# A change to a kernel

A Trainium2 kernel in raw Bass. Each change is traced through the code before it is run; then its result is given, and at the end why.

## The inputs

From the reference program:

~~~python
kernel_name = 'mk_sandwich_d1_jaxref_r2_9a5a61'
~~~

The reference program's inputs, by name, type and shape:

~~~text
L0_attn_x: float32 [2, 4096, 512]
L0_attn_w_qkv: float32 [1536, 512]
L0_attn_w_proj: float32 [512, 512]
L0_attn_b_proj: float32 [512]
L0_ffn_Wq: float32 [512, 512]
L0_ffn_Wk: float32 [512, 512]
L0_ffn_Wv: float32 [512, 512]
L0_ffn_Wqa: float32 [512, 64]
L0_ffn_Wqb: float32 [64, 512]
L0_ffn_Wka: float32 [512, 64]
L0_ffn_Wkb: float32 [64, 512]
L0_ffn_Wg1a: float32 [512, 16]
L0_ffn_Wg1b: float32 [16, 512]
L0_ffn_bg1: float32 [512]
L0_ffn_Wg2a: float32 [512, 16]
L0_ffn_Wg2b: float32 [16, 512]
L0_ffn_bg2: float32 [512]
L0_ffn_We: float32 [512, 4]
L0_ffn_Wga: float32 [512, 64]
L0_ffn_Wgb: float32 [64, 512]
L0_ffn_norm_w: float32 [64]
L0_ffn_Wo: float32 [512, 512]
~~~

## The kernel

This version passes the check below. Parts that the changes do not touch are left out, as marked.

~~~python
import concourse.bass as bass
from concourse import mybir
from contextlib import ExitStack
BATCH, SEQ, C = 2, 4096, 512
P = 128
KT = C // P
TILES = SEQ // P
GT = 4
GROUPS = TILES // GT
H1, D1 = 16, 32
H2, D2 = 8, 64
PAIRS = H2 // 2
# ... lines 13 to 21 left out
W_SCALE = 64.0
QZ_SCALE = 64.0
TINY = 1e-30
LS_SCALE = 16.0
S_SCALE = 8.0
REGION2 = 13056
ACT_SET_LN_EXP = 6
CONSTS = {}
# ... lines 30 to 37 left out
def sandwich_kernel(nc, x_d, wqkv_d, wproj_d, bproj_d, wb_d, wl_d, ws_d, wo_d, nw_d, consts_d, out_d):
    f32, f16 = mybir.dt.float32, mybir.dt.float16
    ALU = mybir.AluOpType
# ... lines 41 to 47 stand in the diff
    q_g = q_d.rearrange("(g t) p c -> g t p c", t=GT)
# ... lines 49 to 55 stand in the diff
        ws = sb("ws", 2, 5, C, dt=f16)
        wo = sb("wo", 2, KT, C, dt=f16)
        nw = sb("nw", 1)
        cst = sb("cst", N_CONSTS)
        zero_eps = sb("zero_eps", 1)
        eps_scaled = sb("eps_scaled", 1)
        ident16 = sb("ident16", P, dt=f16)
        def const(name):
            a, b = CONSTS[name]
            return cst[:, a:b]
# ... lines 66 to 72 stand in the diff
        kden = sb("kden", KT, P)
        region = sb("region", REGION)
        region2 = sb("region2", REGION2)
        cursor = [0, 0]
        def cut(*shape, own=0, dt=f32):
            n = 1
            for k in shape:
                n *= k
            words = n // 2 if dt == f16 else n
            a = (region, region2)[own][:, cursor[own]:cursor[own] + words]
            cursor[own] += words
            if dt == f16:
                a = a.bitcast(f16)
            if len(shape) == 1:
# ... lines 87 to 102 stand in the diff
        xnT, qz16 = cut(2, KT, P, dt=f16), cut(2, KT, P, dt=f16)
        logit_s, lowf = cut(4), cut(2, P)
        low = cut(4, P, dt=f16)
        gch = cut(3 * C)
        logsig = cut(3, C)
        ls16 = gch[:, 0:2 * C].bitcast(f16).rearrange("p (x a b) -> p x a b", x=2, a=2)
# ... lines 109 to 116 left out
        state = cut(PAIRS, PATHS, P, own=1)
        carry = cut(PAIRS, PATHS, D2, own=1)
        sil, x1 = cut(2, C, own=1), cut(2, C, own=1)
        loaded_at = cursor[1]
        xb, qb, ob = cut(2, C, own=1), cut(2, KT, P, own=1), cut(2, C, own=1)
# ... lines 122 to 133 stand in the diff
        osq = qz = og
        same_c, same_d = sb("same_c", P), sb("same_d", P, dt=f16)
        ones16 = sb("ones16", P, dt=f16)
        centred16, halves16 = sb("centred16", P, dt=f16), sb("halves16", 2, dt=f16)
        mb = sb("mb", NEXP, P)
        lab_i = sb("lab_i", P, dt=f16)
        z = sb("z", P)
        st = sb("st", 3, 6)
# ... lines 142 to 149 stand in the diff
        oms, oln, ors = sb("oms", H2), sb("oln", H2), sb("ors", H2)
        psum = ctx.enter_context(nc.psum_tensor("psum", [P, 8, 512], f32))
        bank = [psum[:, i, :] for i in range(8)]
        bank16 = [x.bitcast(f16) for x in bank]
        sems = {}
        def S(name):
            if name not in sems:
# ... lines 157 to 173 stand in the diff
                S(name)
        def cur(n):
            return n + 2
        def prev(n):
            return n + 1
        def loads(n, p):
            return (n - p) * 8 + 16
        def wait_alone(eng, sem, value):
            eng.wait_ge(sem, value)
            eng.nop(nofuse=True)
        def whole(ap):
            return ap.rearrange("p a b -> p (a b)")
        def batches(eng):
            return eng.Fori(0, BATCH)
# ... lines 188 to 195 stand in the diff
                    sp.dma_start(q_g[bass.ds(g, 1), t, :, :].rearrange("a p c -> (a p) c"),
                                 q4[:, t, :, :].rearrange("p a b -> p (a b)")).then_inc(S("q4_out"), 16)
            def load(j, p):
                sp.dma_start(xb[:, p, :], x_p[bass.ds(j, 1), p, :, :].rearrange("a p c -> (a p) c")).then_inc(S(f"xb{p}_in"), 16)
                sp.dma_start(qb[:, p, :, :].rearrange("p a b -> p (a b)"),
                             q_p[bass.ds(j, 1), p, :, :].rearrange("a p c -> (a p) c")).then_inc(S(f"qb{p}_in"), 16)
            def store(j, p):
                wait_alone(sp, S("out_ok"), cur(j * 2 + p))
# ... lines 204 to 222 stand in the diff
                for p in range(2):
                    load(j0, p)
                with sp.Fori(b * (TILES // 2) + 1, b * (TILES // 2) + TILES // 2) as j:
                    for p in range(2):
                        wait_alone(sp, S("x1_ok"), j * 2 + p)
                        wait_alone(sp, S("qz_ok"), j * 2 + p)
                        load(j, p)
                        store(j - 1, p)
            for p in range(2):
                wait_alone(sp, S(f"out{p}"), BATCH * (TILES // 2 * 16) + 1)
        @block.tensor
        def _(pe):
            mm = nc.tensor.matmul
# ... lines 236 to 238 left out
            def mm3(out, lhs, rhs, start, stop):
                mm(out, lhs(0), rhs(0), start=start, stop=False)
                mm(out, lhs(0), rhs(1), start=False, stop=False)
                return mm(out, lhs(1), rhs(0), start=False, stop=stop)
            def den(n, p, back=False):
                pe.wait_ge(S(f"qb{p}_in"), loads(n, p))
                if back:
                    pe.wait_ge(S("on_ok"), prev(n - 1))
                else:
                    pe.wait_ge(S("out_ok"), n)
# ... lines 249 to 264 left out
            def xn_transpose(n):
                pe.wait_ge(S("xn_ok"), cur(n))
                for g in range(KT):
                    for part in range(2):
                        at = (part * KT + g) * P
# ... lines 270 to 297 left out
            def wide(n, where, w0, done):
                for g in range(KT):
                    last = mm3(bank[where], lambda x: xnT[:, x, g, :], lambda x: wb[:, x, g, w0:w0 + C], g == 0, g == KT - 1)
                last.then_inc(S(done), 1)
# ... lines 302 to 383 left out
            def og_transpose(n, ahead):
# ... lines 385 to 387 left out
                for g in range(KT):
                    for part in range(2):
                        at = (part * KT + g) * P
# ... lines 391 to 397 left out
            def step(n, p, front=True, back=True, ahead=True):
# ... lines 399 to 429 left out
                if ahead:
                    bc(n + 1)
                if back:
                    out_mm(m)
# ... lines 434 to 501 stand in the diff
                den(n0, 0)
                bc(n0, ahead=False)
                pe.wait_ge(S("mix_ok"), b * 2 + 2)
                step(n0, 0, back=False)
                with pe.Fori(b * TILES + 1, b * TILES + TILES - 1, 2) as n:
# ... lines 507 to 511 left out
        def _(act):
            ac = nc.scalar.activation
            act.add_instruction(mybir.InstLoadActFuncSet(name=nc.get_next_instruction_name(), act_func_set_id=ACT_SET_LN_EXP,
                                                         ins=[], outs=[]))
# ... lines 516 to 523 stand in the diff
                ac(lnv[:, k, :], mv[:, k, 1:2], ACT.Ln, bias=eps[:, :]).then_inc(S(f"lnv{k}_ok"), 1)
                act.wait_ge(S(f"lnv{k}_ok"), n + 1)
                ac(rstd[:, k, :], lnv[:, k, :], ACT.Exp, scale=-0.5).then_inc(S(f"rstd{k}"), 1)
            def to_cols(n, dst, where, k, done):
                act.wait_ge(S("tr_pe"), n * 4 + 2 + k)
                ac(dst.rearrange("p a b -> p (a b)"), bank[where], ACT.Copy).then_inc(S(done), 1)
# ... lines 530 to 533 left out
            def front_low(n):
                act.wait_ge(S("t_pe"), cur(n))
                act.wait_ge(S("q1_pe"), prev(n))
                ac(xnT.rearrange("p x a b -> p (x a b)"), bank16[7], ACT.Copy).then_inc(S("xnT_ok"), 1)
                act.wait_ge(S("low_pe"), cur(n))
                act.wait_ge(S("low_ok"), prev(n))
                ac(lowf[:, 0, :], bank[7][:, 0:P], ACT.Identity, bias=one_rows, scale=1.0 / (W_SCALE * S_SCALE))
                ac(lowf[:, 1, :], bank[7][:, P:2 * P], ACT.Copy, scale=1.0 / (W_SCALE * S_SCALE)).then_inc(S("low1_ok"), 1)
                ac(logit_s, bank[7][:, 2 * P:2 * P + NEXP], ACT.Copy, scale=1.0 / W_SCALE).then_inc(S("low0_ok"), 1)
                act.wait_ge(S("ldiff_ok"), n + 1)
                ac(lexp[:, :], ldiff[:, :], ACT.Exp, accum_out=lsum[:, :]).then_inc(S("lexp_ok"), 1)
            def front_gates(n, part):
                if part == 1:
                    act.wait_ge(S("abs_ok"), cur(n))
                    ac(gch, gch, ACT.Exp, scale=-1.0).then_inc(S("ex_ok"), 1)
# ... lines 549 to 554 left out
            def front_sig(n):
                act.wait_ge(S("ls_ok"), cur(n))
                ac(ls16[:, 0].rearrange("p a b -> p (a b)"), logsig[:, 0:2, :].rearrange("p a b -> p (a b)"), ACT.Copy,
                   scale=LS_SCALE).then_inc(S("lsh_ok"), 1)
# ... lines 559 to 575 left out
            def front_exs(n, p):
                act.wait_ge(S("sum_pe"), cur(n))
                act.wait_ge(S("state_ok"), prev(n))
                ac(exs[:, p, :, :, :].rearrange("p a b c -> p (a b c)"), bank[5][:, 0:PAIRS * 10], ACT.Exp,
                   scale=1.0 / LS_SCALE).then_inc(S("exs_ok"), 1)
# ... lines 581 to 604 left out
            def step(n, p, front=True, back=True):
# ... lines 606 to 627 left out
                    front_exps(n)
                    front_exs(n, p)
# ... lines 630 to 678 stand in the diff
                step(n0, 0, back=False)
                with act.Fori(b * TILES + 1, b * TILES + TILES - 1, 2) as n:
                    step(n, 1)
                    step(n + 1, 0)
                step(n0 + TILES - 1, 1)
                step(n0 + TILES, 0, front=False)
                for p in range(2):
                    wait_alone(act, S("out_ok"), cur(n0 + TILES - 2 + p))
# ... lines 687 to 689 left out
        def _(pool):
            for name in CREDITS["gpsimd"]:
                pool.sem_inc(S(name), 1)
            pool.wait_ge(S("setup"), 1)
            pool.nop(nofuse=True)
# ... lines 695 to 721 stand in the diff
                pool.wait_ge(S("state_ok"), cur(n))
                pool.wait_ge(S("inter_pe"), prev(n))
                for e in range(NEXP):
                    last = nc.gpsimd.tensor_tensor(qm[:, e, :, :], q2T, mb[:, e, :].unsqueeze(1).to_broadcast([P, PAIRS, P]), ALU.mult)
                last.then_inc(S("qm_ok"), 1)
            def back_am(n):
                pool.wait_ge(S("am2_ok"), cur(n))
                pool.wait_ge(S("am1_ok"), cur(n))
                nc.gpsimd.tensor_tensor(am1[:, :, :, :], am1[:, :, :, :], am2[:, :, :, :], ALU.add).then_inc(S("am_ok"), 1)
            def front_vm(n):
                pool.wait_ge(S("v_ok"), cur(n))
                pool.wait_ge(S("hm_ok"), cur(n))
                wait_alone(pool, S("u_pe"), prev(n))
                for e in range(NEXP):
                    last = nc.gpsimd.tensor_scalar(vm[:, e, :], v, m4[:, e:e + 1], 1.0, ALU.mult, ALU.mult)
                last.then_inc(S("vm_ok"), 1)
            def front_k2(n):
                pool.wait_ge(S("kfac_ok"), n + 1)
                nc.gpsimd.tensor_tensor(kd.rearrange("p (h d) -> p h d", h=H2), kd.rearrange("p (h d) -> p h d", h=H2),
                                        kfac[:, :].unsqueeze(2).to_broadcast([P, H2, D2]), ALU.mult).then_inc(S("kr_ok"), 1)
                pool.wait_ge(S("e2_ok"), cur(n))
                pool.wait_ge(S("kr_ok"), cur(n))
                nc.gpsimd.tensor_tensor(k2g, kd, em2, ALU.mult).then_inc(S("k2g_ok"), 1)
            def front_state(n):
                pool.wait_ge(S("decay_ok"), n + 1)
                pool.wait_ge(S("inter_pe"), prev(n))
                pool.wait_ge(S("carry_ok"), prev(n))
                pool.wait_ge(S("vm_ok"), cur(n))
                for odd, done in ((0, "state_half"), (1, "state_ok")):
# ... lines 751 to 753 left out
                    nc.gpsimd.tensor_tensor(state[h, :, :, h], carry[h, :, :, :],
                                            decay[h, :, :].unsqueeze(3).to_broadcast([D2, PAIRS, PATHS, D2]),
                                            ALU.mult).then_inc(S(done), 1)
            def step(n, p, front=True, back=True):
                if back:
                    back_qm(n - 1)
                    back_am(n - 1)
                if front:
# ... lines 762 to 771 stand in the diff
                    step(n, 1)
                    step(n + 1, 0)
                step(n0 + TILES - 1, 1)
                step(n0 + TILES, 0, front=False)
        @block.vector
        def _(dve):
# ... lines 778 to 780 left out
            ve.memset(zero_eps[:, :], EPS)
            ve.memset(eps_scaled[:, :], EPS * W_SCALE * W_SCALE)
            ve.memset(z[:, :], 0.0)
            ve.memset(exs[:, :, :, :, :], 1.0)
            ve.memset(mv[:, :, :], 1.0)
# ... lines 786 to 797 stand in the diff
            def heads(ap):
                return ap.rearrange("p (h d) -> p h d", h=H2)
            def wide(ap, n):
                return ap.unsqueeze(2).to_broadcast([ap.shape[0], ap.shape[1], n])
            def stats(n, k, src):
                ve.bn_stats(st[:, k, :], src).then_inc(S(f"st{k}_ok"), 1)
                wait_alone(dve, S(f"st{k}_ok"), n + 1)
                ve.bn_aggr(mv[:, k, :], st[:, k, :]).then_inc(S(f"mv{k}_ok"), 1)
            def normed(n, k, dst, src, done, value):
                dve.wait_ge(S(f"rstd{k}"), n + 1)
                ve.tensor_scalar(dst, src, mv[:, k, 0:1], rstd[:, k, :], ALU.subtract, ALU.mult).then_inc(S(done), 1)
                dve.wait_ge(S(done), value)
            def split(n, dst, src, high, done):
                ve.tensor_copy(dst[:, 0], src).then_inc(S(high), 1)
                dve.wait_ge(S(high), n + 1)
                ve.tensor_tensor(dst[:, 1], src, dst[:, 0], ALU.subtract).then_inc(S(done), 1)
            def front_y(n):
                dve.wait_ge(S("y_pe"), cur(n))
                ve.scalar_tensor_tensor(y, bank[6], 1.0 / (QZ_SCALE * W_SCALE), bproj[:, :], ALU.mult, ALU.add).then_inc(S("y_ok"), 1)
            def front_y_stats(n):
                dve.wait_ge(S("y_ok"), cur(n))
                stats(n, 0, y)
                dve.wait_ge(S("mv0_ok"), n + 1)
                ve.tensor_scalar(y, y, mv[:, 0, 0:1], None, ALU.subtract).then_inc(S("yc_ok"), 1)
            def front_residual(n, p):
                dve.wait_ge(S("yc_ok"), n + 1)
                dve.wait_ge(S("rstd0"), n + 1)
                dve.wait_ge(S(f"xb{p}_in"), loads(n, p))
# ... lines 826 to 832 stand in the diff
                dve.wait_ge(S("rstd1"), n + 1)
                dve.wait_ge(S("t_pe"), prev(n))
                ve.tensor_scalar(xn[:, 0], xc, rstd[:, 1, :], None, ALU.mult).then_inc(S("xnh_ok"), 1)
                dve.wait_ge(S("xnh_ok"), n + 1)
                ve.scalar_tensor_tensor(xn[:, 1], xc, rstd[:, 1, :], xn[:, 0], ALU.mult, ALU.subtract).then_inc(S("xn_ok"), 1)
            def back_masks(n):
                dve.wait_ge(S("a_pe"), n * 2 + 2)
                dve.wait_ge(S("o_pe"), prev(n))
# ... lines 841 to 843 left out
                last.then_inc(S("am1_ok"), 1)
            def back_masks2(n):
                dve.wait_ge(S("a_pe"), n * 2 + 3)
                dve.wait_ge(S("am_ok"), prev(n))
# ... lines 848 to 850 left out
                last.then_inc(S("am2_ok"), 1)
            def back_carry(n):
                dve.wait_ge(S("u_pe"), cur(n))
                dve.wait_ge(S("state_ok"), cur(n))
# ... lines 855 to 872 left out
                ve.tensor_tensor(low[up, 3, :], lowf[down, 1, :], low[down, 3, :], ALU.subtract).then_inc(S("low_ok"), 1)
# ... lines 874 to 884 left out
                ve.tensor_scalar(lab_i[:, :], ident, lab[:, :], None, ALU.mult).then_inc(S("labi_ok"), 1)
# ... lines 886 to 976 left out
                ve.tensor_tensor(ob[:, p, :], ob[:, p, :], x1[:, p, :], ALU.add).then_inc(S("out_ok"), 1)
            def step(n, p, front=True, back=True, ahead=True):
# ... lines 979 to 1018 left out
                    front_gated_q2(n)
                if back:
# ... lines 1021 to 1068 stand in the diff
                dve.wait_ge(S("carry_zero"), b + 1)
                dve.wait_ge(S("mix_f_ok"), b + 1)
                ve.tensor_scalar(flat(mix[:, 0]), flat(mix_f), W_SCALE, None, ALU.mult).then_inc(S("mix_ok"), 1)
                n0 = b * TILES
                ahead_z(n0)
                dve.wait_ge(S("mix_ok"), b * 2 + 1)
                ve.scalar_tensor_tensor(flat(mix[:, 1]), flat(mix_f), W_SCALE, flat(mix[:, 0]), ALU.mult, ALU.subtract).then_inc(S("mix_ok"), 1)
# ... lines 1076 to 1083 left out
def layouts(i):
# ... lines 1085 to 1096 left out
    for gate, (w, bias) in enumerate((("L0_ffn_Wg1b", "L0_ffn_bg1"), ("L0_ffn_Wg2b", "L0_ffn_bg2"))):
# ... lines 1098 to 1104 left out
    def put(name, value):
        lo, hi = CONSTS[name]
# ... lines 1107 to 1120 left out
    return {
        "x": np.ascontiguousarray(a["L0_attn_x"].reshape(BATCH * SEQ, C)),
        "wqkv": tiles(a["L0_attn_w_qkv"].T),
        "wproj": tiles(a["L0_attn_w_proj"].T),
        "bproj": np.ascontiguousarray(np.broadcast_to(a["L0_attn_b_proj"][None], (P, C))),
        "wb": tiles(np.concatenate([a["L0_ffn_Wq"], a["L0_ffn_Wk"], a["L0_ffn_Wv"]], 1)),
        "wl": tiles(low),
        "ws": second,
        "wo": tiles(a["L0_ffn_Wo"]),
        "nw": np.ascontiguousarray(np.tile(a["L0_ffn_norm_w"], 2)[:, None]),
# ... lines 1131 to 1143 left out
~~~

## The check

Each version is built for the chip and then run in the instruction-level simulator with its race detector on. The run must end, and the outputs must be finite and agree with the reference within bounds. A version can fail by a data race, a semaphore race, a deadlock, NaN or inf, wrong values, a read of memory that it has not written, or a refusal by the build. The simulator fills memory that was never written with NaN and refuses most reads of bytes that still belong to an earlier tile.

## Change 1, to the kernel above

~~~diff
--- before.py
+++ after.py
@@ -41,7 +41,7 @@
     ACT = mybir.ActivationFunctionType
     X = mybir.AxisListType.X
     q_d = nc.dram_tensor("q_cols", [BATCH * TILES, P, KT * P], f32, kind="Internal").ap()
-    x_g = x_d.rearrange("(g t p) c -> g p t c", p=P, t=GT)
+    x_t = x_d.rearrange("(n p) c -> n p c", p=P)
     x_p = x_d.rearrange("(j a p) c -> j a p c", p=P, a=2)
     out_p = out_d.rearrange("(j a p) c -> j a p c", p=P, a=2)
     q_p = q_d.rearrange("(j a) p c -> j a p c", a=2)
@@ -49,7 +49,7 @@
     with ExitStack() as ctx:
         def sb(name, *shape, dt=f32):
             return ctx.enter_context(nc.sbuf_tensor(name, [P, *shape], dt))
-        wqkv = sb("wqkv", 2, KT, 3 * C, dt=f16)
+        wqk = sb("wqk", 2, KT, 2 * C, dt=f16)
         bproj = sb("bproj", C)
         wb = sb("wb", 2, KT, 3 * C, dt=f16)
         wl = sb("wl", 2, KT, L_COLS, dt=f16)
@@ -66,7 +66,6 @@
         ident, causal, centred, halves = const("ident"), const("causal"), const("centred"), const("halves")
         blocks, score, one_rows = const("blocks"), const("score"), const("one_rows")
         sel_den = const("sel_den").rearrange("p (g m) -> p g m", g=KT)
-        CTXW = P + 1
         mix = sb("mix", 2, KT, C, dt=f16)
         sel_k = sb("sel_k", KT, P)
         rk = sb("rk", KT)
@@ -87,16 +86,19 @@
                 return a
             names = "abcd"[:len(shape)]
             return a.rearrange(f"p ({' '.join(names)}) -> p {' '.join(names)}", **dict(zip(names, shape)))
-        xn4 = cut(2, GT, C, dt=f16)
+        xn8 = cut(2 * GT, 2 * C, dt=f16)
         xT4 = cut(2, 2, KT, GT * P, dt=f16)
         q4 = cut(GT, KT, P)
-        kk, vv = cut(C), cut(KT, CTXW)
-        xf4 = cut(GT, C)
-        mix_f = xf4
-        ctx_sum, ctx_blk = cut(KT, CTXW), cut(KT, P)
+        xf = cut(C)
+        k16 = cut(2, C, dt=f16)
         assert cursor[0] <= REGION, cursor
-        cursor[0] = GT * C
-        w_in = cut(KT, 3 * C)
+        cursor[0] = 0
+        moment = cut(KT, C)
+        ctxT = cut(KT, P)
+        cursor[0] = 2 * GT * C
+        w_in = cut(KT, 2 * C)
+        cursor[0] = 2 * GT * C
+        mix_f = cut(KT, C)
         cursor[0] = 0
         y, xn = cut(C), cut(2, C, dt=f16)
         xc = y
@@ -122,12 +124,15 @@
         assert cursor[1] <= REGION2, cursor
         cursor[1] = loaded_at
         x4 = cut(GT, C, own=1)
+        kacc = cut(2, C, own=1)
+        assert cursor[1] <= REGION2, cursor
         cursor[1] = 0
         wb_in, wl_in, ws_in = cut(KT * 3 * C, own=1), cut(KT * L_COLS, own=1), cut(5 * C, own=1)
         assert cursor[1] <= loaded_at, cursor
         wo_in = mix.rearrange("p x a b -> p (x a b)").bitcast(f32)
         cursor[1] = 0
-        wproj = cut(KT, C, own=1)
+        wproj, wv = cut(KT, C, own=1), cut(KT, C, own=1)
+        ksum_c = sb("ksum_c", KT)
         decay = sb("decay", PAIRS, PATHS)
         exs = sb("exs", 2, PAIRS, PATHS, 2)
         og, og16, ogT = sb("og", C), sb("og16", 2, C, dt=f16), sb("ogT", 2, KT, P, dt=f16)
@@ -142,8 +147,9 @@
         mv = sb("mv", 3, 2)
         lnv = sb("lnv", 3, 1)
         rstd = sb("rstd", 3, 1)
-        lnv1, rstd1 = sb("lnv1", GT, 1), sb("rstd1", GT, 1)
-        st1, mv1 = sb("st1", GT, 6), sb("mv1", GT, 2)
+        lnv1, rstd1 = sb("lnv1", 1), sb("rstd1", 1)
+        st1, mv1 = sb("st1", 6), sb("mv1", 2)
+        ones = sb("ones", 1)
         lmax, ldiff, lexp, lsum, rr, rq = sb("lmax", 1), sb("ldiff", 4), sb("lexp", 4), sb("lsum", 1), sb("rr", 1), sb("rq", 1)
         lscore, lab, m4, hm = sb("lscore", 4), sb("lab", 1), sb("m4", 4), sb("hm", NEXP, 2, dt=f16)
         kmax, ksum, krec, kfac = sb("kmax", H2), sb("ksum", H2), sb("krec", H2), sb("kfac", H2)
@@ -157,17 +163,17 @@
                 sems[name] = ctx.enter_context(nc.semaphore(name))
             return sems[name]
         CREDITS = {
-            "scalar": ["xT4_full", "kv0_full", "kv1_full", "q_read",
+            "scalar": ["xT4_full", "kh_ok", "q_read",
                        "xnT_ok", "low1_ok", "low0_ok", "lexp_ok", "abs_ok", "ex_ok", "ln_ok", "sig_ok",
                        "v_ok", "ke_ok", "e1_ok", "e2_ok", "exs_ok", "q1T_ok", "k1T_ok", "q2T_ok", "k2T_ok",
                        "osq_ok", "ogT_ok"],
-            "vector": ["xn4_ok", "xf4_ok", "low_ok", "ctx_ok", "y_ok", "x1_ok", "xn_ok", "am1_ok", "am2_ok", "carry_ok", "labi_ok",
+            "vector": ["xn8_ok", "xf_ok", "kl_ok", "low_ok", "y_ok", "x1_ok", "xn_ok", "am1_ok", "am2_ok", "carry_ok", "labi_ok",
                        "same_ok", "mb_ok", "ls_ok", "lsl_ok", "sil_ok", "kd_ok", "k1g_ok", "q1g_ok", "q2g_ok",
                        "z_ok", "qz_ok", "on_ok", "og_ok", "obn_ok", "out_ok", "hm_ok"],
-            "tensor": ["xT4_pe", "q_pe", "kv_done", "ctx_tile_pe", "y_pe", "tr_pe", "a_pe", "t_pe", "u_pe", "low_pe",
+            "tensor": ["xT4_pe", "q_pe", "k_pe", "moment_pe", "y_pe", "tr_pe", "a_pe", "t_pe", "u_pe", "low_pe",
                        "inter_pe", "rx_pe", "g_pe", "o_pe", "k1_pe", "k2_pe", "q1_pe", "cum1_pe", "cum_pe", "sum_pe",
                        "den_pe", "og_pe", "bc_pe", "wo_pe", "v_pe"],
-            "gpsimd": ["qm_ok", "am_ok", "vm_ok", "kr_ok", "k2g_ok", "state_ok"],
+            "gpsimd": ["kacc_ok", "qm_ok", "am_ok", "vm_ok", "kr_ok", "k2g_ok", "state_ok"],
         }
         for names in CREDITS.values():
             for name in names:
@@ -188,8 +194,8 @@
         block = ctx.enter_context(nc.Block())
         @block.sync
         def _(sp):
-            def load_group(g):
-                sp.dma_start(x4, x_g[bass.ds(g, 1), :, :, :].rearrange("a p t c -> (a p) t c")).then_inc(S("x4_in"), 16)
+            def load_tile(u, slot):
+                sp.dma_start(x4[:, slot, :], x_t[bass.ds(u, 1), :, :].rearrange("a p c -> (a p) c")).then_inc(S(f"x4{slot}_in"), 16)
             def store_q(g):
                 wait_alone(sp, S("q_read"), g * KT + KT + 1)
                 for t in range(GT):
@@ -204,19 +210,20 @@
                 sp.dma_start(out_p[bass.ds(j, 1), p, :, :].rearrange("a p c -> (a p) c"), ob[:, p, :]).then_inc(S(f"out{p}"), 16)
             sp.dma_start(cst[:, :], consts_d).then_inc(S("consts_in"), 16)
             for k in range(KT):
-                sp.dma_start(w_in[:, k, :], wqkv_d[:, k, :]).then_inc(S(f"wqkv{k}_in"), 16)
+                sp.dma_start(w_in[:, k, :], wqkv_d[:, k, 0:2 * C]).then_inc(S(f"wqk{k}_in"), 16)
             for name in ("q4_out", "out0", "out1"):
                 sp.sem_inc(S(name), 1)
             with batches(sp) as b:
                 g0 = b * GROUPS
                 wait_alone(sp, S("x1_ok"), b * TILES + 1)
                 wait_alone(sp, S("qz_ok"), b * TILES + 1)
-                load_group(g0)
+                for t in range(GT):
+                    load_tile(g0 * GT + t, t)
                 with sp.Fori(b * GROUPS, b * GROUPS + GROUPS - 1) as g:
-                    wait_alone(sp, S("xf4_ok"), cur(g))
-                    load_group(g + 1)
+                    for t in range(GT):
+                        wait_alone(sp, S("xf_ok"), cur(g * GT + t))
+                        load_tile((g + 1) * GT + t, t)
                     store_q(g)
-                wait_alone(sp, S("xf4_ok"), cur(g0 + GROUPS - 1))
                 store_q(g0 + GROUPS - 1)
                 wait_alone(sp, S("q4_out"), (b + 1) * (16 * GT * GROUPS) + 1)
                 j0 = b * (TILES // 2)
@@ -434,68 +441,74 @@
                 if front:
                     half_sums(n)
             with batches(pe) as b:
-                def transpose4(g, t):
-                    if t == 0:
-                        pe.wait_ge(S("xn4_ok"), cur(g))
-                    pe.wait_ge(S("xT4_full"), g * GT + max(t, 1))
+                def transpose4(g, p, t):
+                    u = g * GT + t
+                    pe.wait_ge(S("xn8_ok"), cur(u))
+                    pe.wait_ge(S("xT4_full"), u)
                     for k in range(KT):
                         for part in range(2):
                             at = (part * KT + k) * P
-                            last = nc.tensor.transpose(bank16[t % 2][:, at:at + P], xn4[:, part, t, k * P:(k + 1) * P], ident16[:, :])
+                            last = nc.tensor.transpose(bank16[t % 2][:, at:at + P],
+                                                       xn8[:, p * GT + t, part * C + k * P:part * C + (k + 1) * P], ident16[:, :])
                     last.then_inc(S("xT4_pe"), 1)
-                def context(g, t):
-                    pe.wait_ge(S("kv0_full"), g * GT + t + 2)
-                    pe.wait_ge(S("kv1_full"), g * GT + t + 2)
-                    if t == 0:
-                        pe.wait_ge(S("ctx_ok"), prev(g))
-                    for h in range(KT):
-                        last = mm(bank[6 + h // 2][:, (h % 2) * CTXW:(h % 2 + 1) * CTXW], kk[:, h * P:(h + 1) * P], vv[:, h, :],
-                                  start=(t == 0 and h % 2 == 0), stop=(t == GT - 1), skip_group_check=True)
-                    last.then_inc(S("ctx_tile_pe"), 1)
+                def keys(g, p, t):
+                    u = g * GT + t
+                    pe.wait_ge(S("xT4_full"), cur(u))
+                    pe.wait_ge(S("kl_ok"), prev(u))
+                    for k in range(KT):
+                        last = mm3(bank[2], lambda x: xT4[:, p, x, k, t * P:(t + 1) * P], lambda x: wqk[:, x, k, C:2 * C],
+                                   k == 0, k == KT - 1)
+                    last.then_inc(S("k_pe"), 1)
+                def queries(g, p, m):
+                    if m == 0:
+                        pe.wait_ge(S("xT4_full"), g * GT + GT + 1)
+                    pe.wait_ge(S("q_read"), g * KT + m + 1)
+                    for k in range(KT):
+                        last = mm3(bank[3], lambda x: wqk[:, x, k, m * P:(m + 1) * P], lambda x: xT4[:, p, x, k, :],
+                                   k == 0, k == KT - 1)
+                    last.then_inc(S("q_pe"), 1)
+                def moments(g, p, t, first, final):
+                    pe.wait_ge(S("kl_ok"), cur(g * GT + t))
+                    for j in range(KT):
+                        for x, y_, begins, ends in ((0, 0, True, False), (0, 1, False, False), (1, 0, False, True)):
+                            last = mm(bank[4 + j], xn8[:, p * GT + t, x * C + j * P:x * C + (j + 1) * P], k16[:, y_, :],
+                                      start=first and begins, stop=final and ends, skip_group_check=True)
+                    last.then_inc(S("moment_pe"), 1)
                 def group(g, p, first=False, ahead=True):
-                    pe.wait_ge(S("xT4_full"), g * GT + GT + 1)
-                    pe.wait_ge(S("q_read"), g * KT + 1)
-                    for m in range(KT):
-                        if m >= 2:
-                            pe.wait_ge(S("q_read"), g * KT + m)
-                        for k in range(KT):
-                            last = mm3(bank[2 + m % 2], lambda x: wqkv[:, x, k, m * P:(m + 1) * P], lambda x: xT4[:, p, x, k, :],
-                                       k == 0, k == KT - 1)
-                        last.then_inc(S("q_pe"), 1)
-                        if m == 0 and not first:
-                            context(g - 1, GT - 1)
                     for t in range(GT):
-                        for side in range(2):
-                            pe.wait_ge(S(f"kv{side}_full"), g * GT + t + 1)
-                            for k in range(KT):
-                                last = mm3(bank[4 + side], lambda x: xT4[:, p, x, k, t * P:(t + 1) * P],
-                                           lambda x: wqkv[:, x, k, C * (1 + side):C * (2 + side)], k == 0, k == KT - 1)
-                            last.then_inc(S("kv_done"), 1)
-                            if side == 0:
-                                if t > 0:
-                                    context(g, t - 1)
-                                if ahead:
-                                    transpose4(g + 1, t)
+                        keys(g, p, t)
+                        if ahead:
+                            transpose4(g + 1, 1 - p, t)
+                        queries(g, p, t)
+                        moments(g, p, t, first and t == 0, not ahead and t == GT - 1)
                 g0 = b * GROUPS
                 for t in range(GT):
-                    transpose4(g0, t)
+                    transpose4(g0, 0, t)
                 group(g0, 0, first=True)
                 with pe.Fori(b * GROUPS + 1, b * GROUPS + GROUPS - 1, 2) as g:
                     group(g, 1)
                     group(g + 1, 0)
                 group(g0 + GROUPS - 1, 1, ahead=False)
-                context(g0 + GROUPS - 1, GT - 1)
-                pe.wait_ge(S("ctx_blk_ok"), b + 1)
+                pe.wait_ge(S("kacc_ok"), cur(b * TILES + TILES - 1))
                 for g in range(KT):
-                    last = nc.tensor.transpose(bank[0][:, g * P:(g + 1) * P], ctx_blk[:, g, :], ident)
-                last.then_inc(S("ctx_blk_pe"), 1)
+                    for x in range(2):
+                        last = mm(bank[1][:, g:g + 1], kacc[:, x, g * P:(g + 1) * P], ones[:, :], start=(x == 0), stop=(x == 1))
+                last.then_inc(S("ctx_pe"), 1)
+                pe.wait_ge(S("moment_ok"), b * 2 + 2)
+                pe.wait_ge(S("wv_in"), b * 16 + 16)
+                for g in range(KT):
+                    for j in range(KT):
+                        last = mm(bank[0][:, g * P:(g + 1) * P], wv[:, j, g * P:(g + 1) * P], moment[:, j, g * P:(g + 1) * P],
+                                  start=(j == 0), stop=(j == KT - 1))
+                last.then_inc(S("ctx_pe"), 1)
+                pe.wait_ge(S("ctx_ok"), b * 5 + 2)
                 for g in range(KT):
                     last = nc.tensor.transpose(bank[5][:, g * P:(g + 1) * P], kden[:, g, :], ident)
-                last.then_inc(S("kden_pe"), 1)
-                pe.wait_ge(S("ctxT_ok"), b + 1)
+                last.then_inc(S("ctx_pe"), 1)
+                pe.wait_ge(S("ctx_ok"), b * 5 + 5)
                 pe.wait_ge(S("wproj_in"), b * 16 + 16)
                 for g in range(KT):
-                    mm(bank[1 + g], ctx_sum[:, g, 0:P], wproj[:, g, :], start=True, stop=True).then_inc(S("mix_pe"), 1)
+                    mm(bank[(1, 2, 3, 4)[g]], ctxT[:, g, :], wproj[:, g, :], start=True, stop=True).then_inc(S("mix_pe"), 1)
                 pe.wait_ge(S("mix_f_ok"), b + 1)
                 pe.wait_ge(S("sel_k_ok"), b + 1)
                 n0 = b * TILES
@@ -516,8 +529,8 @@
             for name in CREDITS["scalar"]:
                 act.sem_inc(S(name), 1)
             for k in range(KT):
-                act.wait_ge(S(f"wqkv{k}_in"), 16)
-                ac(wqkv[:, 0, k, :], w_in[:, k, :], ACT.Copy, scale=W_SCALE).then_inc(S("wqkv_high"), 1)
+                act.wait_ge(S(f"wqk{k}_in"), 16)
+                ac(wqk[:, 0, k, :], w_in[:, k, :], ACT.Copy, scale=W_SCALE).then_inc(S("wqk_high"), 1)
             act.wait_ge(S("setup"), 1)
             def rstd_of(n, k, done_stat, eps=zero_eps):
                 act.wait_ge(S(done_stat), n + 1)
@@ -630,49 +643,54 @@
                 if back:
                     back_norm3(m)
             with batches(act) as b:
-                def norm4(g):
-                    act.wait_ge(S("mv1_all"), g + 1)
-                    ac(lnv1[:, :, :], mv1[:, :, 1:2], ACT.Ln, bias=zero_eps[:, :]).then_inc(S("lnv_all"), 1)
-                    act.wait_ge(S("lnv_all"), g + 1)
-                    ac(rstd1[:, :, :], lnv1[:, :, :], ACT.Exp, scale=-0.5).then_inc(S("rstd1_all"), 1)
+                def norm_tile(u):
+                    act.wait_ge(S("xmv_ok"), u + 1)
+                    ac(lnv1[:, :], mv1[:, 1:2], ACT.Ln, bias=zero_eps[:, :]).then_inc(S("xlnv_ok"), 1)
+                    act.wait_ge(S("xlnv_ok"), u + 1)
+                    ac(rstd1[:, :], lnv1[:, :], ACT.Exp, scale=-0.5).then_inc(S("xrstd_ok"), 1)
                 def full4(g, p, t):
-                    act.wait_ge(S("xT4_pe"), g * GT + t + 2)
+                    act.wait_ge(S("xT4_pe"), cur(g * GT + t))
                     ac(xT4[:, p, :, :, t * P:(t + 1) * P].rearrange("p x k c -> p (x k) c"),
                        bank16[t % 2].rearrange("p (k c) -> p k c", k=2 * KT), ACT.Copy).then_inc(S("xT4_full"), 1)
-                def group(g, p, ahead=True):
-                    act.wait_ge(S("q4_out"), g * (16 * GT) + 1)
-                    for m in range(KT):
-                        act.wait_ge(S("q_pe"), g * KT + m + 2)
-                        ac(q4[:, :, m, :], bank[2 + m % 2].rearrange("p (t c) -> p t c", t=GT), ACT.Relu,
-                           scale=1.0 / W_SCALE).then_inc(S("q_read"), 1)
-                        if ahead and m == 0:
-                            norm4(g + 1)
+                def key_high(u):
+                    act.wait_ge(S("k_pe"), cur(u))
+                    act.wait_ge(S("moment_pe"), prev(u))
+                    act.wait_ge(S("kacc_ok"), prev(u))
+                    ac(k16[:, 0, :], bank[2], ACT.Relu).then_inc(S("kh_ok"), 1)
+                def query(g, m):
+                    if m == 0:
+                        act.wait_ge(S("q4_out"), g * (16 * GT) + 1)
+                    act.wait_ge(S("q_pe"), g * KT + m + 2)
+                    ac(q4[:, :, m, :], bank[3].rearrange("p (t c) -> p t c", t=GT), ACT.Relu,
+                       scale=1.0 / W_SCALE).then_inc(S("q_read"), 1)
+                def group(g, p, ahead=True, more=True):
                     for t in range(GT):
-                        act.wait_ge(S("kv_done"), 2 * (g * GT + t) + 2)
-                        act.wait_ge(S("ctx_tile_pe"), g * GT + t + 1)
-                        ac(kk, bank[4], ACT.Relu, scale=1.0 / W_SCALE).then_inc(S("kv0_full"), 1)
+                        if more if t == GT - 1 else ahead:
+                            norm_tile(g * GT + t + GT + 1)
+                        key_high(g * GT + t)
                         if ahead:
                             full4(g + 1, 1 - p, t)
-                        act.wait_ge(S("kv_done"), 2 * (g * GT + t) + 3)
-                        ac(vv[:, :, 0:P], bank[5].rearrange("p (k c) -> p k c", k=KT), ACT.Copy,
-                           scale=1.0 / W_SCALE).then_inc(S("kv1_full"), 1)
+                        query(g, t)
                 g0 = b * GROUPS
-                norm4(g0)
-                for t in range(GT):
-                    full4(g0, 0, t)
+                for t in range(GT + 1):
+                    norm_tile(g0 * GT + t)
+                    if t < GT:
+                        full4(g0, 0, t)
                 with act.Fori(b * GROUPS, b * GROUPS + GROUPS - 2, 2) as g:
                     group(g, 0)
                     group(g + 1, 1)
-                group(g0 + GROUPS - 2, 0)
-                group(g0 + GROUPS - 1, 1, ahead=False)
-                act.wait_ge(S("ctx_blk_pe"), b + 1)
-                ac(ctx_sum[:, :, 0:P], bank[0].rearrange("p (k c) -> p k c", k=KT), ACT.Copy).then_inc(S("ctxT_ok"), 1)
-                act.wait_ge(S("kden_pe"), b + 1)
+                group(g0 + GROUPS - 2, 0, more=False)
+                group(g0 + GROUPS - 1, 1, ahead=False, more=False)
+                act.wait_ge(S("moment_pe"), cur(b * TILES + TILES - 1))
+                for j in range(2):
+                    last = ac(moment[:, j, :], bank[4 + j], ACT.Copy)
+                last.then_inc(S("moment_ok"), 1)
+                act.wait_ge(S("ctx_pe"), b * 3 + 3)
                 ac(sel_k[:, :, :].rearrange("p a b -> p (a b)"), bank[5], ACT.Copy, scale=QZ_SCALE).then_inc(S("sel_k_ok"), 1)
                 for g in range(KT):
                     act.wait_ge(S("mix_pe"), b * KT + g + 1)
                     if g == 0:
-                        act.wait_ge(S("rk_ok"), b * 2 + 2)
+                        act.wait_ge(S("ctx_ok"), b * 5 + 4)
                     last = ac(mix_f[:, g, :], bank[1 + g], ACT.Copy, scale=rk[:, g:g + 1])
                 last.then_inc(S("mix_f_ok"), 1)
                 n0 = b * TILES
@@ -695,27 +713,40 @@
             for dst, src in ((bproj[:, :], bproj_d), (nw[:, :], nw_d), (wb_in, whole(wb_d)),
                              (wl_in, whole(wl_d)), (ws_in, whole(ws_d)), (wo_in, whole(wo_d))):
                 pool.dma_start(dst, src).then_inc(S("weights_in"), 16)
-            pool.wait_ge(S("weights_in"), 16 * 6)
-            late = ((wb_in, wb, W_SCALE, 1.0), (wl_in, wl, W_SCALE, 1.0), (ws_in, ws, S_SCALE, 1.0), (wo_in, wo, W_SCALE, nw[:, :]))
-            for src, dst, scale, by in late:
-                last = nc.gpsimd.tensor_scalar(src, src, by, scale, ALU.mult, ALU.mult)
-            last.then_inc(S("late_steps"), 1)
-            pool.wait_ge(S("late_steps"), 1)
-            for src, dst, scale, by in late:
-                last = nc.gpsimd.tensor_scalar(dst[:, 0, :, :].rearrange("p a b -> p (a b)"), src, 1.0, 1.0, ALU.mult, ALU.mult)
-            last.then_inc(S("late_steps"), 1)
-            pool.wait_ge(S("late_steps"), 2)
-            for src, dst, scale, by in late:
-                last = nc.gpsimd.tensor_tensor(dst[:, 1, :, :].rearrange("p a b -> p (a b)"), src,
-                                               dst[:, 0, :, :].rearrange("p a b -> p (a b)"), ALU.subtract)
-            last.then_inc(S("late_steps"), 1)
-            pool.wait_ge(S("late_steps"), 3)
-            gate_rows = ws_in[:, 0:2 * C]
-            nc.gpsimd.tensor_scalar(gate_rows, whole(ws[:, 1, 0:2, :]), const("take_low"), 1.0, ALU.mult, ALU.mult)
-            nc.gpsimd.tensor_scalar(whole(ws[:, 0, 0:2, :]), whole(ws[:, 0, 0:2, :]), const("take_high"), 1.0,
-                                    ALU.mult, ALU.mult).then_inc(S("late_steps"), 1)
-            pool.wait_ge(S("late_steps"), 4)
-            nc.gpsimd.tensor_tensor(whole(ws[:, 0, 0:2, :]), whole(ws[:, 0, 0:2, :]), gate_rows, ALU.add).then_inc(S("late_split"), 1)
+            def late(src, dst, scale, by, n, lo, hi):
+                flat_to = dst.rearrange("p x a b -> p x (a b)")
+                nc.gpsimd.tensor_scalar(src[:, lo:hi], src[:, lo:hi], by, scale, ALU.mult, ALU.mult).then_inc(S("late_steps"), 1)
+                pool.wait_ge(S("late_steps"), 3 * n + 1)
+                nc.gpsimd.tensor_scalar(flat_to[:, 0, lo:hi], src[:, lo:hi], 1.0, 1.0, ALU.mult, ALU.mult).then_inc(S("late_steps"), 1)
+                pool.wait_ge(S("late_steps"), 3 * n + 2)
+                nc.gpsimd.tensor_tensor(flat_to[:, 1, lo:hi], src[:, lo:hi], flat_to[:, 0, lo:hi], ALU.subtract).then_inc(S("late_steps"), 1)
+            def late_piece(n):
+                if n == 0:
+                    pool.wait_ge(S("weights_in"), 16 * 6)
+                if n < 6:
+                    late(wb_in, wb, W_SCALE, 1.0, n, n * 1024, n * 1024 + 1024)
+                elif n < 8:
+                    late(wl_in, wl, W_SCALE, 1.0, n, (n - 6) * 520, (n - 6) * 520 + 520)
+                elif n < 10:
+                    late(ws_in, ws, S_SCALE, 1.0, n, (n - 8) * 1280, (n - 8) * 1280 + 1280)
+                else:
+                    late(wo_in, wo, W_SCALE, nw[:, :], n, (n - 10) * 1024, (n - 10) * 1024 + 1024)
+            def late_gates():
+                pool.wait_ge(S("late_steps"), 36)
+                gate_rows = ws_in[:, 0:2 * C]
+                nc.gpsimd.tensor_scalar(gate_rows, whole(ws[:, 1, 0:2, :]), const("take_low"), 1.0, ALU.mult, ALU.mult)
+                nc.gpsimd.tensor_scalar(whole(ws[:, 0, 0:2, :]), whole(ws[:, 0, 0:2, :]), const("take_high"), 1.0,
+                                        ALU.mult, ALU.mult).then_inc(S("late_steps"), 1)
+                pool.wait_ge(S("late_steps"), 37)
+                nc.gpsimd.tensor_tensor(whole(ws[:, 0, 0:2, :]), whole(ws[:, 0, 0:2, :]), gate_rows, ALU.add).then_inc(S("late_split"), 1)
+                pool.wait_ge(S("late_split"), 1)
+            def load_context_weights():
+                pool.dma_start(wv, wqkv_d[:, :, 2 * C:3 * C]).then_inc(S("wv_in"), 16)
+                pool.dma_start(wproj, wproj_d).then_inc(S("wproj_in"), 16)
+            def add_keys(u):
+                pool.wait_ge(S("kl_ok"), cur(u))
+                pool.wait_ge(S("kacc_ok"), prev(u))
+                nc.gpsimd.tensor_tensor(kacc, kacc, k16, ALU.add).then_inc(S("kacc_ok"), 1)
             def back_qm(n):
                 pool.wait_ge(S("q2T_ok"), cur(n))
                 pool.wait_ge(S("mb_ok"), cur(n))
@@ -762,10 +793,25 @@
                     front_vm(n)
                     front_k2(n)
                     front_state(n)
-            pool.wait_ge(S("late_split"), 1)
-            with batches(pool) as b:
-                wait_alone(pool, S("out_ok"), b * TILES + 1)
-                pool.dma_start(wproj, wproj_d).then_inc(S("wproj_in"), 16)
+            for b in range(BATCH):
+                if b > 0:
+                    wait_alone(pool, S("out_ok"), b * TILES + 1)
+                    for p in range(2):
+                        wait_alone(pool, S(f"out{p}"), b * (TILES // 2 * 16) + 1)
+                nc.gpsimd.memset(kacc, 0.0).then_inc(S("kacc_zero"), 1)
+                pool.wait_ge(S("kacc_zero"), b + 1)
+                if b == 0:
+                    for u in range(TILES):
+                        add_keys(u)
+                        if 4 <= u < 16:
+                            late_piece(u - 4)
+                        elif u == 16:
+                            late_gates()
+                            load_context_weights()
+                else:
+                    load_context_weights()
+                    with pool.Fori(b * TILES, b * TILES + TILES) as u:
+                        add_keys(u)
                 n0 = b * TILES
                 step(n0, 0, back=False)
                 with pool.Fori(b * TILES + 1, b * TILES + TILES - 1, 2) as n:
@@ -786,12 +832,13 @@
             dve.wait_ge(S("consts_in"), 16)
             ve.tensor_copy(ident16[:, :], ident)
             ve.memset(ones16[:, :], 1.0)
+            ve.memset(ones[:, :], 1.0)
             ve.tensor_copy(centred16[:, :], centred)
             ve.tensor_copy(halves16[:, :], halves)
             for k in range(KT):
-                dve.wait_ge(S(f"wqkv{k}_in"), 16)
-                dve.wait_ge(S("wqkv_high"), k + 1)
-                last = ve.scalar_tensor_tensor(wqkv[:, 1, k, :], w_in[:, k, :], W_SCALE, wqkv[:, 0, k, :], ALU.mult, ALU.subtract)
+                dve.wait_ge(S(f"wqk{k}_in"), 16)
+                dve.wait_ge(S("wqk_high"), k + 1)
+                last = ve.scalar_tensor_tensor(wqk[:, 1, k, :], w_in[:, k, :], W_SCALE, wqk[:, 0, k, :], ALU.mult, ALU.subtract)
             last.then_inc(S("setup"), 1)
             def flat(ap):
                 return ap.rearrange("p a b -> p (a b)")
@@ -826,7 +873,7 @@
                 ve.scalar_tensor_tensor(x1[:, p, :], y, rstd[:, 0, :], xb[:, p, :], ALU.mult, ALU.add).then_inc(S("x1_ok"), 1)
                 dve.wait_ge(S("x1_ok"), cur(n))
                 stats(n, 1, x1[:, p, :])
-                dve.wait_ge(S("mv1_ok"), n + 1)
+                dve.wait_ge(S("xmv_ok"), n + 1)
                 ve.tensor_scalar(xc, x1[:, p, :], mv[:, 1, 0:1], None, ALU.subtract).then_inc(S("xc_ok"), 1)
             def front_normed(n):
                 dve.wait_ge(S("xc_ok"), n + 1)
@@ -1021,48 +1068,60 @@
                     back_out(m, mp)
             with batches(dve) as b:
                 dve.wait_ge(S("out_ok"), b * TILES + 1)
-                ve.memset(vv[:, :, P:CTXW], 1.0)
-                ve.memset(ctx_sum[:, :, :], 0.0).then_inc(S("ctx_zero"), 1)
-                dve.wait_ge(S("ctx_zero"), b + 1)
-                def norm4(g):
-                    dve.wait_ge(S("x4_in"), g * 16 + 16)
+                def tile_stats(g, t):
+                    u = g * GT + t
+                    dve.wait_ge(S(f"x4{t}_in"), g * 16 + 16)
+                    ve.bn_stats(st1[:, :], x4[:, t, :]).then_inc(S("xst_ok"), 1)
+                    wait_alone(dve, S("xst_ok"), u + 1)
+                    ve.bn_aggr(mv1[:, :], st1[:, :]).then_inc(S("xmv_ok"), 1)
+                def tile_normed(g, p, t, moments_before=None):
+                    u = g * GT + t
+                    dve.wait_ge(S("xrstd_ok"), u + 1)
+                    ve.tensor_scalar(xf, x4[:, t, :], mv1[:, 0:1], rstd1[:, :], ALU.subtract, ALU.mult).then_inc(S("xf_ok"), 1)
+                    dve.wait_ge(S("xf_ok"), cur(u))
+                    if moments_before is not None:
+                        dve.wait_ge(S("moment_pe"), prev(moments_before))
+                    ve.tensor_copy(xn8[:, p * GT + t, 0:C], xf).then_inc(S("xh_ok"), 1)
+                    dve.wait_ge(S("xh_ok"), u + 1)
+                    ve.tensor_tensor(xn8[:, p * GT + t, C:2 * C], xf, xn8[:, p * GT + t, 0:C], ALU.subtract).then_inc(S("xn8_ok"), 1)
+                def key_low(u):
+                    dve.wait_ge(S("kh_ok"), cur(u))
+                    ve.scalar_tensor_tensor(k16[:, 1, :], bank[2], 0.0, k16[:, 0, :], ALU.max, ALU.subtract).then_inc(S("kl_ok"), 1)
+                def group(g, p, ahead=True, more=True):
                     for t in range(GT):
-                        last = ve.bn_stats(st1[:, t, :], x4[:, t, :])
-                    last.then_inc(S("st1_all"), 1)
-                    wait_alone(dve, S("st1_all"), g + 1)
-                    for t in range(GT):
-                        last = ve.bn_aggr(mv1[:, t, :], st1[:, t, :])
-                    last.then_inc(S("mv1_all"), 1)
-                    dve.wait_ge(S("rstd1_all"), g + 1)
-                    for t in range(GT):
-                        last = ve.tensor_scalar(xf4[:, t, :], x4[:, t, :], mv1[:, t, 0:1], rstd1[:, t, :], ALU.subtract, ALU.mult)
-                    last.then_inc(S("xf4_ok"), 1)
-                    dve.wait_ge(S("xf4_ok"), cur(g))
-                    dve.wait_ge(S("xT4_pe"), g * GT + 1)
-                    ve.tensor_copy(flat(xn4[:, 0]), flat(xf4)).then_inc(S("xh4_ok"), 1)
-                    dve.wait_ge(S("xh4_ok"), g + 1)
-                    ve.tensor_tensor(flat(xn4[:, 1]), flat(xf4), flat(xn4[:, 0]), ALU.subtract).then_inc(S("xn4_ok"), 1)
-                def add_context(g):
-                    dve.wait_ge(S("ctx_tile_pe"), g * GT + GT + 1)
-                    for k in range(2):
-                        last = ve.tensor_tensor(ctx_sum[:, 2 * k:2 * k + 2, :],
-                                                bank[6 + k][:, 0:2 * CTXW].rearrange("p (a b) -> p a b", a=2),
-                                                ctx_sum[:, 2 * k:2 * k + 2, :], ALU.add)
-                    last.then_inc(S("ctx_ok"), 1)
+                        now = g * GT + t
+                        next_g, next_p, next_t = (g + 1, 1 - p, t + 1) if t < GT - 1 else (g + 2, p, 0)
+                        go = more if t == GT - 1 else ahead
+                        if go:
+                            tile_stats(next_g, next_t)
+                        key_low(now)
+                        if go:
+                            tile_normed(next_g, next_p, next_t, now)
                 g0 = b * GROUPS
-                norm4(g0)
-                with dve.Fori(b * GROUPS, b * GROUPS + GROUPS - 1) as g:
-                    norm4(g + 1)
-                    add_context(g)
-                    dve.wait_ge(S("ctx_ok"), cur(g))
-                add_context(g0 + GROUPS - 1)
-                dve.wait_ge(S("ctx_ok"), cur(g0 + GROUPS - 1))
-                ve.tensor_tensor(kden[:, :, :], sel_den, ctx_sum[:, :, P:CTXW].to_broadcast([P, KT, P]), ALU.mult)
-                ve.tensor_tensor(ctx_blk[:, :, :], ctx_sum[:, :, 0:P], blocks.unsqueeze(1).to_broadcast([P, KT, P]), ALU.mult)\
-                    .then_inc(S("ctx_blk_ok"), 1)
-                ve.tensor_scalar(rk[:, :], ctx_sum[:, :, P], TINY, None, ALU.max).then_inc(S("rk_ok"), 1)
-                dve.wait_ge(S("rk_ok"), b * 2 + 1)
-                ve.reciprocal(rk[:, :], rk[:, :]).then_inc(S("rk_ok"), 1)
+                for t in range(GT):
+                    tile_stats(g0, t)
+                    tile_normed(g0, 0, t)
+                tile_stats(g0 + 1, 0)
+                tile_normed(g0 + 1, 1, 0)
+                with dve.Fori(b * GROUPS, b * GROUPS + GROUPS - 2, 2) as g:
+                    group(g, 0)
+                    group(g + 1, 1)
+                group(g0 + GROUPS - 2, 0, more=False)
+                group(g0 + GROUPS - 1, 1, ahead=False, more=False)
+                dve.wait_ge(S("moment_pe"), cur(b * TILES + TILES - 1))
+                for j in range(2, KT):
+                    last = ve.tensor_copy(moment[:, j, :], bank[4 + j])
+                last.then_inc(S("moment_ok"), 1)
+                dve.wait_ge(S("ctx_pe"), b * 3 + 1)
+                ve.tensor_scalar(ksum_c[:, :], bank[1][:, 0:KT], 1.0 / W_SCALE, None, ALU.mult).then_inc(S("ctx_ok"), 1)
+                dve.wait_ge(S("ctx_ok"), b * 5 + 1)
+                ve.tensor_tensor(kden[:, :, :], sel_den, wide(ksum_c[:, :], P), ALU.mult).then_inc(S("ctx_ok"), 1)
+                ve.tensor_scalar(rk[:, :], ksum_c[:, :], TINY, None, ALU.max).then_inc(S("ctx_ok"), 1)
+                dve.wait_ge(S("ctx_ok"), b * 5 + 3)
+                ve.reciprocal(rk[:, :], rk[:, :]).then_inc(S("ctx_ok"), 1)
+                dve.wait_ge(S("ctx_pe"), b * 3 + 2)
+                ve.scalar_tensor_tensor(ctxT, bank[0].rearrange("p (g m) -> p g m", g=KT), 1.0 / W_SCALE,
+                                        blocks.unsqueeze(1).to_broadcast([P, KT, P]), ALU.mult, ALU.mult).then_inc(S("ctx_ok"), 1)
                 dve.wait_ge(S("late_split"), 1)
                 ve.memset(state, 0.0)
                 ve.memset(carry, 0.0).then_inc(S("carry_zero"), 1)
~~~

### Trace

**Step 1. The hunks.**
1. DRAM views: `x_g` by group becomes `x_t` by tile.
2. `wqkv` becomes `wqk` (2C wide); `CTXW` goes.
3. Region 0: `xn8`, `xT4`, `q4`, `xf`, `k16`; overlays `moment`, `ctxT`, `w_in`, `mix_f`.
4. Region 2: `kacc` after `x4`; `wv` beside `wproj`; new `ksum_c`.
5. `st1`, `mv1`, `lnv1`, `rstd1` lose the group axis; `ones` is added.
6. Credits: `kh_ok`, `xn8_ok`, `xf_ok`, `kl_ok`, `k_pe`, `moment_pe`, `kacc_ok`.
7. SP: `load_tile` per slot, semaphores `x4{slot}_in`; `store_q` stays.
8. PE: `keys`, `queries`, `moments`, then k-sum, context and mix matmuls (banks 0 to 7).
9. ACT: `norm_tile`, `key_high`, `query`, `moment` copies.
10. Pool: late weights in 12 pieces, `add_keys`, a Python batch loop.
11. DVE: `ones` memset, `wqk` split; `front_residual` now waits on `xmv_ok`; `tile_stats`, `tile_normed`, `key_low`, tail.

**Step 2. Space and overlays.** In words, region 0 holds xn8 4096, xT4 4096, q4 2048, xf 512, k16 512: 11264. The old layout took 12296 and passed the same assert. `w_in` spans 4096..8192, over xT4 only, and ACT writes xT4 after `act.wait_ge(S("setup"), 1)`. In region 2, x4 (2048) plus kacc (1024) equals xb+qb+ob (3072). kacc lies on ob, and for b=1 the Pool waits on `out_ok` and both `out{p}` before the memset. `moment` and `ctxT` lie on xn8, and are written after `moment_pe` has counted the last tile. Space closes.

**Step 3. Single-buffered statistics.** Can the next tile's `bn_aggr` overwrite `mv1` while ACT's Ln reads it? `tile_normed(u)` waits `xrstd_ok` at u+1, which follows Ln and Exp of u, and only afterwards does DVE reach the next `tile_stats`. `rstd1` is rewritten only after `xmv_ok` of u+1, which DVE raises after it waited on `xf_ok` of u. No hazard here.

**Step 4. k16 and bank 2.** `key_high(u)` waits `moment_pe` and `kacc_ok` at u+1, so the readers of u-1 are done. `key_low` waits `kh_ok`, so ACT and DVE reads of bank 2 are ordered. `keys(u)` waits `kl_ok` at u+1. For u=0 the credits satisfy the waits at u+1. Banks 0 and 1: `transpose4` of tile u waits `xT4_full` ≥ u, that is, tile u-2 copied out. These are ordered.

**Step 5. First loads.** SP in batch 0 loads tiles 0..3, the first load of each slot. Iteration g=0 waits `xf_ok` ≥ 2, 3, 4, 5 and loads tiles 4..7 (second load of each slot, semaphore 32). It then runs `store_q(0)`, which begins with `wait_alone(sp, S("q_read"), g * KT + KT + 1)`: value 5. Only after that does iteration g=1 load tile 8 into slot 0, taking `x40_in` to 48.

DVE's prologue normalises tiles 0..3 and then tile 4. ACT's prologue runs `norm_tile` for 0..4 and `full4` for 0..3. Both need only loads SP has made.

**Step 6. Group 0, t = 0, 1, 2.** ACT runs `norm_tile(g*GT+t+GT+1)`, so tiles 5, 6, 7. DVE runs `tile_stats(1, t+1)`, waiting slots 1, 2, 3 at 32, which SP supplies in iteration 0. PE runs `keys`, `transpose4(1, 1, t)`, `queries(0, 0, t)`, `moments`. ACT ends each trip with `query(0, t)`. `q_read` starts at the credit 1 and reaches 4.

**Step 7. Group 0, t = 3.** Does the lookahead reach beyond what SP has loaded? In ACT's `group(0, 0)` `more` is true, so the trip begins with `norm_tile(0*4+3+4+1)`, tile 8. Its first line is `act.wait_ge(S("xmv_ok"), u + 1)`, value 9.

The ninth `xmv_ok` comes from DVE's `tile_stats(2, 0)`, since at t = GT-1 the next tile is `(g + 2, p, 0)`. That call waits `dve.wait_ge(S(f"x4{t}_in"), g * 16 + 16)`: `x40_in` ≥ 48, the load of tile 8.

SP issues that load in iteration g=1, after `store_q(0)` has seen `q_read` ≥ 5. The fifth count is `query(0, 3)`, which ACT's program places after `norm_tile(8)` and `key_high(3)`. ACT stands in `norm_tile(8)` with `q_read` at 4.

The cycle is: ACT waits on DVE (`xmv_ok` 9), DVE waits on SP (`x40_in` 48), SP waits on ACT (`q_read` 5). Is there another source? `q_read` is raised only by `query` and one credit; `xmv_ok` only by `tile_stats`; slot 0 is loaded only by `load_tile`. Each is a single instruction stream that cannot pass its own wait. Even if ACT got through, DVE sits in `tile_stats(2, 0)` before `key_low(3)`. The cycle is closed on every schedule.

**Step 8. `front_residual`.** `stats(n, 1, ...)` ends with `bn_aggr` raising `mv1_ok`, but the following wait is now `dve.wait_ge(S("xmv_ok"), n + 1)`. Once the first phase of batch b is done, `xmv_ok` is (b+1)*TILES, at least n+1, so this wait holds nothing. The next `tensor_scalar` reads `mv[:, 1, 0:1]` as a per-partition scalar straight after the `bn_aggr` that writes it. The Trainium skill's VectorE page says such a same-engine read comes back stale without a semaphore, so this is a data race. It lies in the second phase, after the point of Step 7.

**Step 9. Remaining places.** The tail of the first phase: ctx_pe counts 3 per batch and ctx_ok 5, and the waits b*3+1, 2, 3 and b*5+1..5 match them. `wv` is read before `ctx_pe` b*3+2, which DVE awaits before `memset(state)`; where `state` lies against `wproj` depends on lines left out. Late pieces: 12 pieces of 3 steps give 36, matching `late_gates`. Pool operands are all SBUF. PSUM operands of `key_low` and `ctxT` are one per instruction. Nothing here is refused before the run.

**Step 10. Weighing.** Two faults stand. The stale `mv` read is a race in the second phase, which the run never reaches. The three-engine cycle is met in the first group of batch 0 and does not depend on timing. The forecast is a run that stops with ACT, DVE and SP waiting on each other.

Verdict before the run: it deadlocks (chance of passing: 2 in 100).

### Result

The version deadlocked.

~~~text
DeadlockException: Deadlock detected!
simulate(): machine quiescent with 32 timeline(s) still parked — deadlock:
  core 0 I-157: parked on SemWait { wait: SyncWait { sync_type: semaphore, id: 102, ant_name: Some("q_read"), wait_mode: sem_ge_reg, wait_value: None, wait_reg: Some("SP_tmp_145") }, receive_overhead_ns: 0 }
  core 0 I-2509: parked on SemWait { wait: SyncWait { sync_type: semaphore, id: 208, ant_name: Some("xmv_ok"), wait_mode: sem_ge_reg, wait_value: None, wait_reg: Some("Activation_tmp_2506") }, receive_overhead_ns: 8 }
  core 0 I-3173: parked on SemWait { wait: SyncWait { sync_type: semaphore, id: 124, ant_name: Some("kl_ok"), wait_mode: sem_ge_imm, wait_value: Some(5), wait_reg: None }, receive_overhead_ns: 8 }
  core 0 I-3854: parked on SemWait { wait: SyncWait { sync_type: semaphore, id: 189, ant_name: Some("x40_in"), wait_mode: sem_ge_reg, wait_value: None, wait_reg: Some("DVE_tmp_3851") }, receive_overhead_ns: 7 }
  core 0 I-585: parked on SemWait { wait: SyncWait { sync_type: semaphore, id: 124, ant_name: Some("kl_ok"), wait_mode: sem_ge_reg, wait_value: None, wait_reg: Some("PE_tmp_370") }, receive_overhead_ns: 29 }
[cut]
~~~

## Trying a fix

Step 7's cycle: SP I-157 is parked on `q_read`, ACT I-2509 on `xmv_ok`, DVE I-3854 on `x40_in`; both `kl_ok` waits follow. Register values are unprinted, the message cut. SP must load the next slot 0 before `store_q(g)`. Step 8's wait needs `mv1_ok`.

~~~diff
--- before.py
+++ after.py
@@ -220,9 +220,17 @@
                 for t in range(GT):
                     load_tile(g0 * GT + t, t)
-                with sp.Fori(b * GROUPS, b * GROUPS + GROUPS - 1) as g:
-                    for t in range(GT):
+                wait_alone(sp, S("xf_ok"), cur(g0 * GT))
+                load_tile((g0 + 1) * GT, 0)
+                with sp.Fori(b * GROUPS, b * GROUPS + GROUPS - 2) as g:
+                    for t in range(1, GT):
                         wait_alone(sp, S("xf_ok"), cur(g * GT + t))
                         load_tile((g + 1) * GT + t, t)
+                    wait_alone(sp, S("xf_ok"), cur((g + 1) * GT))
+                    load_tile((g + 2) * GT, 0)
                     store_q(g)
+                for t in range(1, GT):
+                    wait_alone(sp, S("xf_ok"), cur((g0 + GROUPS - 2) * GT + t))
+                    load_tile((g0 + GROUPS - 1) * GT + t, t)
+                store_q(g0 + GROUPS - 2)
                 store_q(g0 + GROUPS - 1)
                 wait_alone(sp, S("q4_out"), (b + 1) * (16 * GT * GROUPS) + 1)
@@ -874,5 +882,5 @@
                 dve.wait_ge(S("x1_ok"), cur(n))
                 stats(n, 1, x1[:, p, :])
-                dve.wait_ge(S("xmv_ok"), n + 1)
+                dve.wait_ge(S("mv1_ok"), n + 1)
                 ve.tensor_scalar(xc, x1[:, p, :], mv[:, 1, 0:1], None, ALU.subtract).then_inc(S("xc_ok"), 1)
             def front_normed(n):
~~~

Tile 8 now needs only `xf_ok` of tile 4, raised in DVE's prologue, so `x40_in` reaches 48 before SP waits for `q_read`. Each slot still receives eight loads per batch, in order, and each store keeps its wait. The `mv1_ok` wait orders the scalar read. The new risk is a wrong bound in the peeled last iteration; the larger one is a hidden fault in the never-run tail or second phase, whose overlays rest partly on left-out lines. Chance of passing: 75 in 100.

The patched version passed the check.

The pass confirms that the run gets past group 0 and through the tail and second phase that the first run never reached; the patched version was not run on a chip. The patch cures the cycle and gives up no part of the lookahead: the loads keep their order, and the load of tile (g + 2) * GT into slot 0 only moves from after `store_q(g)` to before it. The `mv1_ok` hunk was not tested alone, so its need rests on the code.

## Why change 1 failed

The rule comes from the code: each engine runs its own stream, so a wait is never met when the only increments that could free it stand behind another parked wait of the same cycle. Before the change the lookahead ended at group g+1, and SP issued `load_group(g + 1)` before `store_q(g)`.

The second fault's rule is that a wait orders a read only if its count cannot be reached before the producer has finished. The increment counted may be the producer's own, or one that is itself ordered after the producer's completion. The old line waited for `mv1_ok`, which `bn_aggr` raises.

A chip would hang too, since the waits are semaphores in the program.

The trace in hindsight. The forecast was right. Step 7 decided it, with the values 9, 48 and 5 that the code gives; the message confirms the semaphores. Its remark on ACT getting through adds no second block: PE issues `queries(0, 0, 3)` before `moments(0, 0, 3)`, so `query(0, 3)` needs no `key_low(3)`. DVE would then be freed by SP's load. The cycle as such does not need that remark. Step 8's second fault, `mv` read after a wait on `xmv_ok` that already holds, was not reached by the failing run. Step 9 left the place of `state` against `wproj` to left-out lines; the patched version ran through those lines and passed.

To carry over. When a consumer's lookahead grows past a group boundary, compare its farthest load with what the loading queue has issued before its next blocking store, and check whether that store waits on work placed after the lookahead.
